# A change to a kernel

A Trainium2 kernel in raw Bass. Each change is traced through the code before it is run; then its result is given, and at the end why.

## The inputs

From the reference program:

~~~python
kernel_name = 'mk_gnn_preln_d4_gnn_r8_ca07e9'
~~~

The reference program's inputs, by name, type and shape:

~~~text
x: float32 [5000, 128]
src: int32 [80000]
dst: int32 [80000]
edge_attr_128: float32 [80000, 128]
edge_attr_4: float32 [80000, 4]
L0_gnn_wq: float32 [128, 128]
L0_gnn_bq: float32 [128]
L0_gnn_wk: float32 [128, 128]
L0_gnn_bk: float32 [128]
L0_gnn_wv: float32 [128, 128]
L0_gnn_bv: float32 [128]
L0_gnn_w_ao: float32 [128, 128]
L0_gnn_b_ao: float32 [128]
L0_gnn_ln1_g: float32 [128]
L0_gnn_ln1_b: float32 [128]
L0_gnn_w_int: float32 [512, 128]
L0_gnn_b_int: float32 [512]
L0_gnn_w_out: float32 [128, 512]
L0_gnn_b_out: float32 [128]
L0_gnn_ln2_g: float32 [128]
L0_gnn_ln2_b: float32 [128]
L0_gnn_w_ih: float32 [384, 128]
L0_gnn_w_hh: float32 [384, 128]
L0_gnn_b_ih: float32 [384]
L0_gnn_b_hh: float32 [384]
L0_gnn_ln3_g: float32 [128]
L0_gnn_ln3_b: float32 [128]
L1_gnn_W1: float32 [128, 128]
L1_gnn_b1: float32 [128]
L1_gnn_gamma: float32 [128]
L1_gnn_beta: float32 [128]
L1_gnn_W2: float32 [128, 128]
L1_gnn_b2: float32 [128]
L1_gnn_eps: float32 [1]
L2_gnn_W_edge: float32 [4, 128, 128]
L2_gnn_b_edge: float32 [4, 128]
L2_gnn_W_ih: float32 [384, 128]
L2_gnn_W_hh: float32 [384, 128]
L2_gnn_b_ih: float32 [384]
L2_gnn_b_hh: float32 [384]
L3_gnn_Wq: float32 [128, 128]
L3_gnn_Wk: float32 [128, 128]
L3_gnn_Wv: float32 [128, 128]
L3_gnn_Wo: float32 [128, 128]
L3_gnn_bo: float32 [128]
L3_gnn_W1: float32 [128, 256]
L3_gnn_b1: float32 [256]
L3_gnn_W2: float32 [256, 128]
L3_gnn_b2: float32 [128]
L3_gnn_bn1_g: float32 [128]
L3_gnn_bn1_b: float32 [128]
L3_gnn_bn2_g: float32 [128]
L3_gnn_bn2_b: float32 [128]
~~~

## The kernel

This version passes the check below. Parts that the changes do not touch are left out, as marked.

~~~python
from contextlib import ExitStack, contextmanager
from itertools import count
import concourse.bass as bass
from concourse import mybir
F32 = mybir.dt.float32
I32 = mybir.dt.int32
ALU = mybir.AluOpType
ACT = mybir.ActivationFunctionType
AX_X = mybir.AxisListType.X
P = 128
N, E, D = 5000, 80000, 128
TILES = E // P
BLOCKS = -(-N // P)
NP = BLOCKS * P
FULL_BLOCKS = N // P
TAIL = N - FULL_BLOCKS * P
GROUP = 4
REGIONS = 4
ROW_C, ROW_K = 7, 96
STEPS = ROW_C * ROW_K
LOOPS = STEPS // (GROUP * REGIONS)
assert STEPS == LOOPS * GROUP * REGIONS and STEPS >= TILES + BLOCKS - 1
PADDED = STEPS + GROUP
ACC_W = 136
ACC_BLOCKS = BLOCKS + 1
Q_W = D + 4
# ... lines 27 to 36 left out
def program(nc, io, out):
    ctx = ExitStack()
    with ctx:
        def sb(name, shape, dt=F32, where=ctx):
            return where.enter_context(nc.sbuf_tensor(name, shape, dt))
        def sems(*names):
            return [ctx.enter_context(nc.semaphore(n)) for n in names]
        spent = []
        @contextmanager
        def block(name, *used):
            with nc.Block(name) as b:
                cleared = [s for s in spent if s not in used]
                assert len(cleared) == len(spent), name
                spent.clear()
                @b.sync
                def _(sp):
                    for s in cleared:
                        sp.sem_clear(s)
                yield b
            spent.extend(used)
        def clear_block(name):
            with block(name):
# ... lines 59 to 62 left out
        rows_dram = nc.dram_tensor("rows_dram", [STEPS // GROUP, P, GROUP * D], F32)
        type_dram = nc.dram_tensor("type_dram", [TILES, P], F32)
        step_block_dram = nc.dram_tensor("step_block_dram", [1, STEPS], I32)
        step_row_dram = nc.dram_tensor("step_row_dram", [1, STEPS], I32)
        ends_dram = nc.dram_tensor("ends_dram", [3, STEPS], F32)
# ... lines 68 to 93 left out
        step_block = sb("step_block", [1, STEPS], I32)
        step_row = sb("step_row", [1, STEPS], I32)
# ... lines 96 to 99 left out
        chain_pen = sb("chain_pen", [GAT_HEADS, 2, STEPS])
        enter_pen = sb("enter_pen", [GAT_HEADS, 2, STEPS])
# ... lines 102 to 104 left out
        t1 = sb("t1", [P, ACC_BLOCKS * Q_W])
        acc = sb("acc", [P, ACC_BLOCKS * ACC_W])
        psum = ctx.enter_context(nc.psum_tensor("psum", [P, 8, CHUNK], F32))
        gathered = sems(*(f"gathered{r}" for r in range(REGIONS)))
        gather_go, act_go = sems("gather_go", "act_go")
        def wcol(name, k=0):
            return vec[:, VEC[name] + k:VEC[name] + k + 1]
        s_load, s_const, s_wt, s_wcopy = sems("weights_loaded", "constant_made", "weight_turned", "weight_copied")
        s_xl, s_rows, s_load2 = sems("x_loaded", "bias_spread", "weights_loaded2")
        with ExitStack() as tmp:
# ... lines 115 to 117 left out
            xrows = acc[:, 0:NP].rearrange("p (b f) -> p b f", f=D)
# ... lines 119 to 140 left out
            with block("constants", s_load, s_load2, s_const, s_wt, s_wcopy, s_xl, s_rows) as b:
# ... lines 142 to 161 left out
                n_x = BLOCKS // 4
# ... lines 163 to 195 left out
                def _(dve):
# ... lines 197 to 201 left out
                    dve.tensor_copy(bedge_rows[:], psum[:, 6, :]).then_inc(s_rows, 1)
                    dve.tensor_scalar(eps_col[:], psum[:, 7, 0:1], 1.0, None, ALU.add).then_inc(s_rows, 1)
                    dve.wait_ge(s_rows, 1)
                    for k, (ih, hh) in enumerate((("b_ih", "b_hh"), ("2_b_ih", "2_b_hh"))):
                        dve.tensor_tensor(gate_bias[:, k, :], vec[:, VEC[ih]:VEC[ih] + 2], vec[:, VEC[hh]:VEC[hh] + 2],
# ... lines 207 to 212 stand in the diff
            eq = xT[:, 0:3 * per_p].rearrange("p (c e) -> p c e", c=3)
            amax, etype = hT[:, 0:per_p], hT[:, per_p:2 * per_p]
            last_dst = sb("last_dst", [1, TILES], I32, tmp)
            last_block = sb("last_block", [1, TILES], I32, tmp)
            reach = sb("reach", [1, TILES], F32, tmp)
            tile_no = sb("tile_no", [1, TILES], F32, tmp)
            reach_all = acc[0:ROW_K, 0:TILES]
            passed = acc[0:ROW_K, TILES:2 * TILES]
            step_no = sb("step_no", [ROW_K, ROW_C], F32, tmp)
            tile_f = sb("tile_f", [ROW_K, ROW_C], F32, tmp)
            block_f = sb("block_f", [ROW_K, ROW_C], F32, tmp)
            tile_i = sb("tile_i", [ROW_K, ROW_C], I32, tmp)
            row_i = sb("row_i", [ROW_K, ROW_C], I32, tmp)
            block_i = sb("block_i", [ROW_K, ROW_C], I32, tmp)
# ... lines 227 to 229 left out
            typ_f = sb("typ_f", [ROW_K, ROW_C, P], F32, tmp)
            src_f = sb("src_f", [ROW_K, ROW_C, P], F32, tmp)
            dst_f = sb("dst_f", [ROW_K, ROW_C, P], F32, tmp)
            loc_f = sb("loc_f", [ROW_K, ROW_C, P], F32, tmp)
            key = sb("key", [ROW_K, ROW_C, P], F32, tmp)
            same = sb("same", [ROW_K, ROW_C, P], F32, tmp)
# ... lines 236 to 256 stand in the diff
                        sp.dma_start(ends_row[h:h + 1, :, :], ends_dram.ap().rearrange("(o a) s -> o a s", o=1)).then_inc(s_in, 16)
                    sp.wait_ge(s_in, 32 + 32 + 16 * GAT_HEADS)
                @b.gpsimd
                def _(pool):
                    pool.iota(tile_no[:], [[1, TILES]], base=0, channel_multiplier=0,
# ... lines 262 to 275 stand in the diff
                @b.vector
                def _(dve):
                    n = [0]
                    def link(ins):
                        n[0] += 1
                        ins.then_inc(s_dve, 1)
                        dve.wait_ge(s_dve, n[0])
                    dve.wait_ge(s_in, 32)
                    dve.wait_ge(s_pe, 2)
# ... lines 285 to 287 left out
                    dve.wait_ge(s_pe, 3)
# ... lines 289 to 291 left out
                        link(dve.tensor_scalar(passed, reach_all, step_no[:, c:c + 1], None, ALU.is_lt))
                        link(dve.tensor_reduce(tile_f[:, c:c + 1], passed, AX_X, ALU.add))
                    link(dve.tensor_scalar(tile_f[:], tile_f[:], float(TILES - 1), None, ALU.min))
                    link(dve.tensor_tensor(block_f[:], step_no[:], tile_f[:], ALU.subtract))
                    link(dve.tensor_scalar(block_f[:], block_f[:], float(BLOCKS), None, ALU.min))
                    link(dve.tensor_scalar(base_f[:], tile_f[:], float(P), None, ALU.mult))
# ... lines 298 to 303 stand in the diff
                    link(dve.tensor_scalar(etype, eq[:, 2, :], -1.0, 2.0, ALU.mult, ALU.add))
                    for t in (1, 0):
                        link(dve.tensor_scalar(eq[:, t, :], eq[:, t, :], -1.0, 1.0, ALU.mult, ALU.add))
                        link(dve.tensor_tensor(etype, etype, eq[:, t, :], ALU.mult))
# ... lines 308 to 314 stand in the diff
                    for c in range(ROW_C):
                        link(dve.tensor_scalar(loc_f[:, c, :], dst_f[:, c, :], base_f[:, c:c + 1], None, ALU.subtract))
                    link(dve.tensor_scalar(key[:], loc_f[:], 0.0, None, ALU.is_ge))
                    link(dve.tensor_scalar(same[:], loc_f[:], float(P - 1), None, ALU.is_le))
                    link(dve.tensor_tensor(key[:], key[:], same[:], ALU.mult))
                    link(dve.tensor_scalar(dst_f[:], dst_f[:], 1.0, None, ALU.add))
# ... lines 321 to 327 left out
                    dve.sem_inc(s_mid, 1)
# ... lines 329 to 337 left out
                            link(dve.tensor_scalar(to[:, c, :], to[:, c, :], BIG, None, ALU.mult))
                    dve.wait_ge(s_in, 32 + 32 + 16 * GAT_HEADS)
                    link(dve.memset(goes_on, 0.0))
                    link(dve.tensor_tensor(goes_on[:, 1:STEPS], ends_row[:, 0, 1:STEPS], ends_row[:, 1, 0:STEPS - 1], ALU.is_equal))
                    for d in range(2):
                        link(dve.tensor_scalar(enter_pen[:, d, :], goes_on[:, d:STEPS + d], 1.0, BIG, ALU.subtract, ALU.mult))
                        link(dve.tensor_tensor(chain_pen[:, d, :], goes_on[:, d:STEPS + d], ends_row[:, 2, :], ALU.mult))
                        link(dve.tensor_scalar(chain_pen[:, d, :], chain_pen[:, d, :], 1.0, BIG, ALU.subtract, ALU.mult))
                    dve.wait_ge(s_g, 16 * 3 * ROW_C)
                    link(dve.scalar_tensor_tensor(out=typ_f[:], in0=src_f[:], scalar=4.0, in1=typ_f[:], op0=ALU.mult, op1=ALU.add))
                    link(dve.memset(dst_local[:, STEPS:PADDED], -1.0))
                    link(dve.memset(src_idx[:, STEPS:PADDED], 0))
                    dve.sem_inc(s_mid, 1)
                    for k, (to, of) in enumerate(((src_idx, 2), (typed_idx, 4), (dst_local, 6))):
                        dve.wait_ge(s_pe, 4 + k)
                        n_bank = CHUNK // ROW_K
                        link(dve.tensor_copy(to[:, 0:n_bank * ROW_K], psum[:, of, 0:n_bank * ROW_K]))
                        link(dve.tensor_copy(to[:, n_bank * ROW_K:STEPS], psum[:, of + 1, 0:STEPS - n_bank * ROW_K]))
                @b.tensor
                def _(pe):
                    pe.wait_ge(s_dve, 3)
                    pe.matmul(psum[0:ROW_K, 0, :], ones[0:1, 0:ROW_K], reach[:, 0:CHUNK], start=True, stop=True)
                    pe.matmul(psum[0:ROW_K, 1, 0:TILES - CHUNK], ones[0:1, 0:ROW_K], reach[:, CHUNK:TILES],
                              start=True, stop=True).then_inc(s_pe, 1)
                    pe.wait_ge(s_mid, 4)
                    n_bank = CHUNK // ROW_K
                    for of, bank in ((src_f, 2), (typ_f, 4), (loc_f, 6)):
                        for c in range(ROW_C):
                            at = (c % n_bank) * ROW_K
                            ins = pe.transpose(psum[:, bank + c // n_bank, at:at + ROW_K], of[:, c, :], ident[0:ROW_K, 0:ROW_K])
                        ins.then_inc(s_pe, 1)
        def at_least(eng, sem, value):
            if not (isinstance(value, int) and value <= 0):
                eng.wait_ge(sem, value)
        def turns(eng, body):
            body(0)
            with eng.Fori(1, LOOPS - 1) as i:
                body(i)
            body(LOOPS - 1)
        def led(i, r, lead=2):
            i2, r2 = i + (r + lead) // REGIONS, (r + lead) % REGIONS
            return None if isinstance(i2, int) and i2 >= LOOPS else (i2, r2)
        def step_of(i, r, u=0):
            return i * (REGIONS * GROUP) + (r * GROUP + u)
        def region_of(i, r):
            return i * REGIONS + r
        ROWS = LOOPS * GROUP * 16
        def landed(i, base):
            return base + (i + 1) * (GROUP * 16)
        def acc_rows(c, lo, n):
            return acc[:, bass.ds(c * (4 * ACC_W), 4 * ACC_W)].rearrange("p (b w) -> p b w", w=ACC_W)[:, :, lo:lo + n]
        def cols(c):
            return bass.ds(c * CHUNK, CHUNK)
# ... lines 391 to 408 left out
        ln_summed, ln_centred, ln_squared, ln_varied, ln_rooted, ln_inverse, ln_spread, ln_normed, ln_done, ln_eps = sems(
            "ln_summed", "ln_centred", "ln_squared", "ln_varied", "ln_rooted", "ln_inverse", "ln_spread", "ln_normed", "ln_done", "ln_eps")
        def layer_norm(name, src, dst, eps, gain=None, shift=None, also=None):
            with ExitStack() as tmp:
                xc = acc[:, 0:2 * U * CHUNK].rearrange("p (a u f) -> p a u f", a=2, u=U)
# ... lines 414 to 416 left out
                with block(name, ln_summed, ln_centred, ln_squared, ln_varied, ln_rooted, ln_inverse, ln_spread, ln_normed, ln_done,
                           ln_eps) as b:
                    @b.tensor
                    def _(pe):
                        def sums(i):
                            for u in range(U):
                                at_least(pe, ln_centred, i * U + (u - 2))
                                pe.matmul(psum[:, (i * U + u) % 3, :], ones[:], src[:, cols(i * U + u)], start=True, stop=True).then_inc(ln_summed, 1)
# ... lines 425 to 440 left out
                        sums(0)
                        for i in range(CHUNKS // U):
                            variances(i)
                            if i + 1 < CHUNKS // U:
                                sums(i + 1)
# ... lines 446 to 491 left out
        r_staged, r_turned, r_copied, r_query, r_bias = sems("rows_staged", "rows_turned", "rows_copied", "rows_query", "rows_bias")
        r_stored = sems(*(f"rows_stored{u}" for u in range(V)))
        def node_rows(name, src, queries):
            with ExitStack() as tmp:
# ... lines 496 to 498 left out
                with block(name, r_staged, r_turned, r_copied, r_query, r_bias, *r_stored) as b:
                    @b.vector
                    def _(dve):
# ... lines 502 to 504 left out
                        def query(c, u, i):
                            dve.wait_ge(r_turned, c + 1)
                            q = t1[:, bass.ds(c * (4 * Q_W), 4 * Q_W)].rearrange("p (b w) -> p b w", w=Q_W)
# ... lines 508 to 513 left out
                            dve.tensor_reduce(q[:, :, D:Q_W], prod[:].rearrange("p b (h e) -> p b h e", h=GAT_HEADS), AX_X, ALU.add).then_inc(r_bias, 1)
                        dve.memset(t1[:, BLOCKS * Q_W:], 0.0)
                        pairs(dve, query, ahead=stage) if queries else pairs(dve, stage)
                    @b.tensor
                    def _(pe):
                        def turn(c, u, i):
# ... lines 520 to 523 left out
                            for k in range(4):
                                at = slice(k * P, (k + 1) * P)
                                ins = pe.transpose(psum[:, u, at], xs[:, u, at], ident[:])
                                if queries:
                                    ins = pe.matmul(psum[:, 4 + u, at], xs[:, u, at], wt[:, WQ, :], start=True, stop=True)
# ... lines 529 to 545 left out
        def projected_rows(name, src, rhs, width, table, bias=None, query_width=0):
            left = width - query_width
            with ExitStack() as tmp:
                xs = sb(f"{name}_xs", [P, V, CHUNK], F32, tmp)
                rows = sb(f"{name}_rows", [P, V, 4, left], F32, tmp)
                with block(name, r_staged, r_turned, r_copied, r_query, *r_stored) as b:
                    @b.vector
                    def _(dve):
# ... lines 554 to 561 left out
                        def query(c, u, i):
                            for k in range(4):
                                dve.wait_ge(r_turned, c * 4 + (k + 1))
                                dve.tensor_scalar(t1[:, bass.ds(c * CHUNK + k * P, P)], psum[:, 4 * u + k, 0:query_width],
                                                  0.0, None, ALU.add).then_inc(r_query, 1)
                        dve.memset(t1[:, NP:ACC_BLOCKS * D], 0.0)
# ... lines 568 to 590 left out
                            sp.wait_ge(r_copied, c * 4 + 4)
                            sp.dma_start(table[cols(c), :].rearrange("(b p) f -> p b f", p=P), rows[:, u, :, :]).then_inc(r_stored[u], 16)
                        pairs(sp, leave)
                        for stored in r_stored:
                            sp.wait_ge(stored, 16 * (CHUNKS // V))
        p_index, p_selected, p_mixed, p_turned, p_spread, p_projected = sems(
# ... lines 597 to 602 stand in the diff
        index = sb("index", [P, REGIONS, GROUP], I32)
        score = sb("score", [P, STEPS, GAT_HEADS])
        def copy_index(eng, table, i, r, base=None, freed=None):
            if freed is not None:
                if not (isinstance(i, int) and i == 0):
                    eng.wait_ge(gathered[r], landed(i - 1, base))
                at_least(eng, freed, region_of(i, r) - (REGIONS - 1))
            copy = eng.copy if freed is not None else eng.tensor_copy
            copy(index[:, r, :], table[:, bass.ds(step_of(i, r), GROUP)]).then_inc(p_index, 1)
        def gathers(pool, ring, table):
            def body(i):
                for r in range(0, REGIONS, 2):
                    pool.wait_ge(p_index, region_of(i, r) + 2)
                    pool.sem_inc(gather_go, 1)
                    for at in (r, r + 1):
                        for u in range(GROUP):
                            pool.indirect_dma_start(out=ring[:, at, u, :], out_offset=None, in_=table,
                                                    in_offset=bass.IndirectOffsetOnAxis(ap=index[:, at, u:u + 1], axis=0)
                                                    ).then_inc(gathered[at], 16)
            turns(pool, body)
        def make_select(eng, i, r, lo=0, n=GROUP):
            eng.tensor_tensor(select[:, r, lo:lo + n, :], iota_row[:].unsqueeze(1).broadcast_to([P, n, P]),
                              dst_local[:, bass.ds(step_of(i, r, lo), n)].unsqueeze(2).broadcast_to([P, n, P]),
                              ALU.is_equal).then_inc(p_selected, 1)
        loaded = count()
        def by_step(eng, table, first, n, top):
            regs = [eng.alloc_register(name=f"{table.name}_of_step{next(loaded)}") for _ in range(n)]
            eng.load(regs, table[0:1, bass.ds(first, n)])
            return [eng.snap(reg, donate=True).with_bounds(min_val=0, max_val=top) for reg in regs]
        def blocks_of(eng, i, r):
            return by_step(eng, step_block, step_of(i, r), GROUP, BLOCKS)
        def blocks_behind(eng, i):
            behind = 1 if isinstance(i, int) and i == 0 else 0
            all_of = by_step(eng, step_block, step_of(i, behind - 1), (REGIONS - behind) * GROUP, BLOCKS)
            return {r + behind: all_of[r * GROUP:(r + 1) * GROUP] for r in range(REGIONS - behind)}
        def add_blocks(dve, sums, i, r, width, blocks, between=()):
            dve.wait_ge(p_summed, region_of(i, r) + 1)
            for u in range(GROUP):
                to = acc[:, bass.ds(blocks[u] * ACC_W, width)]
                at_least(dve, p_added, region_of(i, r) * GROUP + u)
                dve.tensor_tensor(to, to, sums(r, u), ALU.add).then_inc(p_added, 1)
                if u < len(between):
                    between[u]()
        def sum_pass(name, table, idx, base):
            with ExitStack() as tmp:
                ring = sb(f"{name}_ring", [P, REGIONS, GROUP, D], F32, tmp)
                def sums(r, u):
                    return psum[:, r, u * P:(u + 1) * P]
                with block(name, p_index, p_selected, p_summed, p_added) as b:
# ... lines 652 to 655 left out
                    def _(act):
                        turns(act, lambda i: [copy_index(act, idx, i, r, base, p_summed) for r in range(REGIONS)])
                    @b.vector
                    def _(dve):
                        dve.memset(acc[:], 0.0)
                        make_select(dve, 0, 0)
                        def body(i):
                            for r in range(REGIONS):
                                if nxt := led(i, r, 1):
                                    make_select(dve, *nxt)
                                add_blocks(dve, sums, i, r, D, blocks_of(dve, i, r))
                        turns(dve, body)
                    @b.tensor
                    def _(pe):
                        def body(i):
                            for r in range(REGIONS):
                                pe.wait_ge(p_selected, region_of(i, r) + 1)
                                pe.wait_ge(gathered[r], landed(i, base))
                                at_least(pe, p_added, (region_of(i, r) - (REGIONS - 1)) * GROUP)
                                for u in range(GROUP):
                                    ins = pe.matmul(sums(r, u), select[:, r, u, :], ring[:, r, u, :], start=True, stop=True)
                                ins.then_inc(p_summed, 1)
                        turns(pe, body)
        def gat_score_pass(name, base):
            with ExitStack() as tmp:
                RING = REGIONS * GROUP * D
                ring = acc[:, 0:RING].rearrange("p (r u f) -> p r u f", r=REGIONS, u=GROUP)
                attr = acc[:, RING:2 * RING].rearrange("p (r u f) -> p r u f", r=REGIONS, u=GROUP)
# ... lines 684 to 691 left out
                def queries(r):
                    return psum[:, 4 + 2 * (r % 2):6 + 2 * (r % 2), 0:pair * Q_W].rearrange("p a (b w) -> p a b w", w=Q_W)
                with block(name, p_index, p_selected, p_mixed, p_turned, p_spread, p_projected, p_evacuated, p_multiplied, p_scored,
                           p_score_kept, *p_in, *p_out) as b:
# ... lines 696 to 699 left out
                    def _(sp):
                        def load(i, r):
                            at_least(sp, p_mixed, region_of(i, r) - (REGIONS - 1))
                            for u, row in enumerate(by_step(sp, step_row, step_of(i, r), GROUP, E - P)):
                                sp.dma_start(attr[:, r, u, :], io["edge_attr_128"][bass.ds(row, P), :]).then_inc(p_in[r], 16)
                        def body(i):
                            for r in range(REGIONS):
                                if nxt := led(i, r, 3):
                                    load(*nxt)
                                sp.wait_ge(p_spread, region_of(i, r) + 1)
                                sp.dma_start(rows_dram[bass.ds(region_of(i, r), 1), :, :].rearrange("a p (u f) -> (a p) u f", f=D),
# ... lines 711 to 714 left out
                        for r in range(REGIONS):
                            sp.wait_ge(p_out[r], 16 * LOOPS)
                    @b.scalar
                    def _(act):
                        def turned(i, r):
# ... lines 720 to 722 left out
                            at_least(act, p_projected, region_of(i, r) - 1)
                            act.copy(spread[:, r % 2, :, :], bank4(psum[:, 0, :]))
                            act.copy(mixT[:, r, :, :], bank4(psum[:, 1, :])).then_inc(p_spread, 1)
                        def body(i):
                            for r in range(REGIONS):
                                if nxt := led(i, r, 1):
                                    turned(*nxt)
                                act.wait_ge(p_projected, region_of(i, r) + 1)
# ... lines 731 to 735 left out
                    def _(dve):
                        def lead(i, r):
# ... lines 738 to 740 left out
                            dve.wait_ge(p_in[r], (i + 1) * (16 * GROUP))
                            dve.tensor_tensor(ring[:, r, :, :], ring[:, r, :, :], attr[:, r, :, :], ALU.add).then_inc(p_mixed, 1)
                        def ask(i, r):
                            dve.wait_ge(p_turned, region_of(i, r) + 1)
                            if nxt := led(i, r, REGIONS):
                                copy_index(dve, src_idx, *nxt)
                        def body(i):
                            for r in range(REGIONS):
                                ask(i, r)
                                if nxt := led(i, r):
                                    lead(*nxt)
# ... lines 752 to 761 left out
                                dve.tensor_tensor(score[:, bass.ds(step_of(i, r), GROUP), :].rearrange("p (a b) h -> p a b h", a=2),
                                                  part[:].rearrange("p (a b) h -> p a b h", a=2), queries(r)[:, :, :, D:Q_W],
# ... lines 764 to 770 left out
                    def _(pe):
                        def turn(i, r):
                            j = region_of(i, r)
                            pe.wait_ge(p_mixed, j + 1)
                            at_least(pe, p_spread, j)
# ... lines 776 to 780 left out
                        def body(i):
                            for r in range(REGIONS):
                                j = region_of(i, r)
                                if nxt := led(i, r, 1):
                                    turn(*nxt)
                                blocks = blocks_of(pe, i, r)
                                pe.wait_ge(p_spread, j + 1)
                                at_least(pe, p_score_kept, j - 1)
                                for u in range(GROUP):
                                    pe.matmul(keys(r)[:, u, :], mixT[:, r, u, :], wt[:, WK, :], start=True, stop=True)
                                for u in range(GROUP):
                                    q = t1[:, bass.ds(blocks[u] * Q_W, Q_W)]
                                    ins = pe.matmul(queries(r)[:, u // pair, u % pair, :], spread[:, r % 2, u, :], q, start=True, stop=True)
                                ins.then_inc(p_projected, 1)
                        turn(0, 0)
# ... lines 796 to 801 stand in the diff
                away = sb(f"{name}_away", [P, 2, GROUP, P], F32, tmp)
                def values(r):
# ... lines 804 to 810 stand in the diff
                            for r in range(REGIONS):
                                at_least(sp, p_projected, region_of(i, r) - (REGIONS - 1))
                                sp.dma_start(ring[:, r, :, :], rows_dram[bass.ds(region_of(i, r), 1), :, :].rearrange(
                                    "a p (u f) -> (a p) u f", f=D)).then_inc(p_in[r], 16)
                        turns(sp, body)
                    @b.gpsimd
                    def _(pool):
                        def body(i):
                            for r in range(REGIONS):
                                at_least(pool, p_selected, region_of(i, r) - 1)
# ... lines 821 to 826 stand in the diff
                        def body(i):
                            for r in range(REGIONS):
                                j = region_of(i, r)
                                at_least(act, p_summed, j - (REGIONS - 1))
                                act.wait_ge(p_mixed, j + 1)
                                act.activation(away[:, r % 2, :, :], away[:, r % 2, :, :], ACT.Abs).then_inc(p_spread, 1)
                                act.copy(msg[:, r, :, D:W], score[:, bass.ds(step_of(i, r), GROUP), :]).then_inc(p_weight, 1)
                                act.wait_ge(p_spread, j + 1)
                                act.activation(select[:, r, :, :], away[:, r % 2, :, :], ACT.Relu, scale=-1.0, bias=ones[:, 0:1]).then_inc(p_selected, 1)
                        turns(act, body)
                    @b.vector
                    def _(dve):
                        half = GROUP // 2
                        def weigh(i, r, lo):
                            at = slice(lo, lo + half)
                            dve.tensor_tensor(msg[:, r, at, 0:D].rearrange("p u (h e) -> p u h e", h=GAT_HEADS),
                                              values(r)[:, at, :].rearrange("p u (h e) -> p u h e", h=GAT_HEADS),
                                              msg[:, r, at, D:W].unsqueeze(3).broadcast_to([P, half, GAT_HEADS, D // GAT_HEADS]),
                                              ALU.mult).then_inc(p_weighted, 1)
                        def weighing(i, r):
                            dve.wait_ge(p_projected, region_of(i, r) + 1)
# ... lines 848 to 853 stand in the diff
                                nxt, last = led(i, r, 1), led(i, r, -1)
                                if isinstance(last[0], int) and last[0] < 0:
                                    weighing(*nxt)
                                    continue
# ... lines 858 to 868 stand in the diff
                            pe.wait_ge(p_in[r], (i + 1) * 16)
                            at_least(pe, p_weighted, (region_of(i, r) - 1) * 2)
                            for u in range(GROUP):
                                ins = pe.matmul(values(r)[:, u, :], ring[:, r, u, :], wt[:, WV, :], start=True, stop=True)
                            ins.then_inc(p_projected, 1)
                        def body(i):
                            for r in range(REGIONS):
                                if nxt := led(i, r):
                                    project(*nxt)
                                pe.wait_ge(p_selected, region_of(i, r) + 1)
                                pe.wait_ge(p_weighted, region_of(i, r) * 2 + 2)
                                at_least(pe, p_added, (region_of(i, r) - 1) * GROUP)
                                for u in range(GROUP):
                                    ins = pe.matmul(sums(r, u), select[:, r, u, :], msg[:, r, u, :], start=True, stop=True)
                                ins.then_inc(p_summed, 1)
# ... lines 884 to 886 left out
        def transformer_pass(name, base):
            W = D + L3_HEADS
            HD = D // L3_HEADS
            with ExitStack() as tmp:
# ... lines 891 to 895 left out
                msg = room[:, 3 * GROUP * P:3 * GROUP * P + 2 * GROUP * W].rearrange("p (a u f) -> p a u f", a=2, u=GROUP)
                def q_bank(r):
                    return psum[:, 1 + r % 2, :]
                def sums(r, u):
                    return psum[:, 4 + 2 * (r % 2) + u // 2, (u % 2) * W:(u % 2 + 1) * W]
                with block(name, p_index, p_selected, p_turned, p_spread, p_projected, p_multiplied, p_evacuated, p_scored,
                           p_weight, p_weighted, p_summed, p_added) as b:
# ... lines 903 to 906 left out
                    def _(act):
                        def turned(i, r):
                            act.wait_ge(p_turned, region_of(i, r) + 1)
                            act.copy(spread[:, r % 2, :, :], bank4(psum[:, 0, :])).then_inc(p_spread, 1)
                        def body(i):
                            for r in range(REGIONS):
                                act.wait_ge(p_scored, region_of(i, r) + 1)
                                at_least(act, p_summed, region_of(i, r) - 1)
                                act.activation(msg[:, r % 2, :, D:W], part[:, r % 2, :, :], ACT.Exp, scale=HD ** -0.5).then_inc(p_weight, 1)
                                if nxt := led(i, r):
                                    turned(*nxt)
# ... lines 918 to 921 left out
                    def _(dve):
                        half = GROUP // 2
                        dve.memset(acc[:], 0.0)
                        def body(i):
                            blocks = blocks_behind(dve, i)
                            for r in range(REGIONS):
                                j = region_of(i, r)
                                nxt, last = led(i, r), led(i, r, -1)
                                dve.wait_ge(p_projected, j + 1)
                                dve.wait_ge(gathered[r], landed(i, base))
                                dve.tensor_tensor(prod, ring[:, r, :, 0:D], bank4(q_bank(r)), ALU.mult).then_inc(p_multiplied, 1)
                                if nxt:
                                    at_least(dve, p_summed, region_of(*nxt) - (REGIONS - 1))
                                    make_select(dve, *nxt, 0, half)
# ... lines 936 to 943 left out
                                between = [reduce, clip] + ([lambda: make_select(dve, *nxt, half, half)] if nxt else [])
                                if isinstance(last[0], int) and last[0] < 0:
                                    for piece in between:
                                        piece()
                                else:
                                    add_blocks(dve, sums, *last, W, blocks[r], between)
                                dve.wait_ge(p_weight, j + 1)
                                dve.tensor_tensor(msg[:, r % 2, :, 0:D].rearrange("p u (h e) -> p u h e", h=L3_HEADS),
                                                  ring[:, r, :, D:2 * D].rearrange("p u (h e) -> p u h e", h=L3_HEADS),
                                                  msg[:, r % 2, :, D:W].unsqueeze(3).broadcast_to([P, GROUP, L3_HEADS, HD]),
                                                  ALU.mult).then_inc(p_weighted, 1)
                                if nxt := led(i, r, REGIONS):
                                    dve.wait_ge(p_weighted, j + 1)
                                    copy_index(dve, src_idx, *nxt)
                        for r in range(REGIONS):
                            copy_index(dve, src_idx, 0, r)
                        for r in range(2):
                            make_select(dve, 0, r, 0, half)
                            make_select(dve, 0, r, half, half)
                        turns(dve, body)
                        add_blocks(dve, sums, LOOPS - 1, REGIONS - 1, W, blocks_of(dve, LOOPS - 1, REGIONS - 1))
                    @b.tensor
                    def _(pe):
                        def turn(i, r):
                            pe.wait_ge(p_selected, region_of(i, r) * 2 + 2)
                            at_least(pe, p_spread, region_of(i, r))
# ... lines 970 to 972 left out
                        def queries(i, r):
                            blocks = blocks_of(pe, i, r)
                            pe.wait_ge(p_spread, region_of(i, r) + 1)
                            at_least(pe, p_multiplied, region_of(i, r) - 1)
                            for u in range(GROUP):
                                q = t1[:, bass.ds(blocks[u] * D, D)]
                                ins = pe.matmul(q_bank(r)[:, u * P:(u + 1) * P], spread[:, r % 2, u, :], q, start=True, stop=True)
                            ins.then_inc(p_projected, 1)
                        def body(i):
                            for r in range(REGIONS):
                                if nxt := led(i, r, 1):
                                    queries(*nxt)
                                if nxt := led(i, r):
                                    turn(*nxt)
                                pe.wait_ge(p_weighted, region_of(i, r) + 1)
                                at_least(pe, p_added, (region_of(i, r) - 1) * GROUP)
                                for u in range(GROUP):
                                    ins = pe.matmul(sums(r, u), select[:, r, u, :], msg[:, r % 2, u, :], start=True, stop=True)
                                ins.then_inc(p_summed, 1)
# ... lines 992 to 995 left out
        s_scores_turned, s_scores_copied, s_max, s_ends_turned, s_chain, s_chain_io, s_exp, s_weights_turned, s_weights_kept = sems(
            "scores_turned", "scores_copied", "max_step", "ends_turned", "chain_ready", "chain_moved", "weights_made",
            "weights_turned", "weights_kept")
        s_in_dram, = sems("enter_in_dram")
# ... lines 1000 to 1002 left out
        def gat_softmax(name):
# ... lines 1004 to 1006 left out
            with ExitStack() as tmp:
                scores = sb(f"{name}_scores", [ROW_K, HC, P], F32, tmp)
                run_f = acc[0:ROW_K, 0:HC * P].rearrange("k (a p) -> k a p", p=P)
                run_b = t1[0:ROW_K, 0:HC * P].rearrange("k (a p) -> k a p", p=P)
# ... lines 1011 to 1014 left out
                row_max = t1[0:GAT_HEADS, HC * P:HC * P + 2 * STEPS].rearrange("h (d s) -> h d s", d=2)
                chain = acc[0:GAT_HEADS, HC * P:HC * P + 2 * STEPS].rearrange("h (d s) -> h d s", d=2)
                with block(name, s_scores_turned, s_scores_copied, s_max, s_ends_turned, s_chain, s_chain_io, s_exp,
# ... lines 1018 to 1050 left out
                    def _(act):
# ... lines 1052 to 1058 left out
                        for h in range(0, GAT_HEADS, 2):
                            act.wait_ge(s_weights_turned, h + 1)
                            act.copy(score[:, 0:per_bank * ROW_K, h], psum[:, 2 * h, 0:per_bank * ROW_K])
                            act.copy(score[:, per_bank * ROW_K:STEPS, h], psum[:, 2 * h + 1, 0:STEPS - per_bank * ROW_K]).then_inc(s_weights_kept, 1)
                    @b.vector
                    def _(dve):
                        n = [0]
                        def link(ins):
                            n[0] += 1
                            ins.then_inc(s_max, 1)
                            dve.wait_ge(s_max, n[0])
# ... lines 1070 to 1079 left out
                        dve.sem_inc(s_chain, 1)
# ... lines 1081 to 1087 left out
                        link(dve.tensor_tensor(row_max[:, 0, 1:STEPS], chain[:, 0, 0:STEPS - 1], enter_pen[:, 0, 1:STEPS], ALU.add))
                        link(dve.tensor_tensor(row_max[:, 1, 0:STEPS - 1], chain[:, 1, 1:STEPS], enter_pen[:, 1, 0:STEPS - 1], ALU.add))
                        dve.sem_inc(s_chain, 1)
# ... lines 1091 to 1093 left out
                        for h in range(GAT_HEADS):
# ... lines 1095 to 1101 left out
                            assert n[0] == max_done[h]
                        for h in range(1, GAT_HEADS, 2):
                            dve.wait_ge(s_weights_turned, h + 1)
                            dve.tensor_copy(score[:, 0:per_bank * ROW_K, h], psum[:, 2 * h, 0:per_bank * ROW_K])
                            dve.tensor_copy(score[:, per_bank * ROW_K:STEPS, h], psum[:, 2 * h + 1, 0:STEPS - per_bank * ROW_K])
        d_rows, d_turned, d_mixed, d_product, d_done, d_link = sems(
            "rows_ready", "turned_ready", "mixed_ready", "product_ready", "chunk_done", "rows_step")
        def from_rows(name, dst, heads=0, eps=0.0, offset=None, mix=None, weight=None, bias=None, residual=None):
            with ExitStack() as tmp:
# ... lines 1111 to 1113 left out
                with block(name, d_rows, d_turned, d_mixed, d_product, d_done, d_link) as b:
# ... lines 1115 to 1184 left out
        def feed_forward(name, src, dst, function, w_in, b_in, w_out, b_out):
            K = len(w_in)
            with ExitStack() as tmp:
                inner = sb(f"{name}_inner", [P, V, K, CHUNK], F32, tmp)
                with block(name, d_turned, d_mixed, d_product, d_done) as b:
# ... lines 1190 to 1220 left out
        g_product, g_gated, g_reset, g_new, g_read, g_step = sems(
            "gru_products", "gru_gates", "gru_reset_applied", "gru_new", "gru_banks_read", "gru_step")
        def gru(name, msg, h, w_ih, w_hh, gates, b_in, b_hn):
            with ExitStack() as tmp:
                gate = sb(f"{name}_gate", [P, V, 2, CHUNK], F32, tmp)
                new = sb(f"{name}_new", [P, V, CHUNK], F32, tmp)
                with block(name, g_product, g_gated, g_reset, g_new, g_read, g_step) as b:
# ... lines 1228 to 1265 left out
        b_stats, b_root, b_applied, b_scale, b_done = sems("bn_step", "bn_rooted", "bn_applied", "bn_product", "bn_done")
        def batch_norm(name, src, gain, shift, dst=None, residual=None, weight=None, bias=None):
            with ExitStack() as tmp:
# ... lines 1269 to 1272 left out
                with block(name, b_stats, b_root, b_applied, b_scale, b_done) as b:
# ... lines 1274 to 1321 left out
        a_added, = sems("state_added")
        def add_state(name, src):
            with block(name, a_added) as b:
# ... lines 1325 to 1327 left out
        o_staged, o_turned, o_copied = sems("out_staged", "out_turned", "out_copied")
        o_stored = sems(*(f"out_stored{u}" for u in range(V)))
        def store(name):
            with ExitStack() as tmp:
                rows = sb(f"{name}_rows", [P, V, CHUNK], F32, tmp)
                state = sb(f"{name}_state", [P, V, CHUNK], F32, tmp)
                with block(name, o_staged, o_turned, o_copied, *o_stored) as b:
# ... lines 1335 to 1428 left out
~~~

## The check

Each version is built for the chip and then run in the instruction-level simulator with its race detector on. The run must end, and the outputs must be finite and agree with the reference within bounds. A version can fail by a data race, a semaphore race, a deadlock, NaN or inf, wrong values, a read of memory that it has not written, or a refusal by the build. The simulator fills memory that was never written with NaN and refuses most reads of bytes that still belong to an earlier tile. The race detector takes semaphore waits and drains, with what follows from them, as order. Queue order serves between TensorE's matmuls and transposes, except in the row-tile case below; on another engine it does not order a compute instruction's write after an earlier compute instruction's read, whatever the distance. It also counts as data races, when nothing orders them, two engines on one PSUM bank and 32-partition quadrant, reads included; two matmuls from different row tiles of one tiling mode into one bank and quadrant; and two Pool instructions in which different Q7 cores both read or both write the same 16 partitions, the cores being counted from each operand's start partition. A wait on an engine's compute instruction covers its earlier compute instructions. Most reads of SBUF or PSUM bytes last written under another tensor's name are refused, padding included.

## Change 1, to the kernel above

~~~diff
--- before.py
+++ after.py
@@ -207,6 +207,7 @@
                                           ALU.add).then_inc(s_rows, 1)
         s_in, s_dve, s_pe, s_mid, s_row, s_g = sems("edges_loaded", "table_step", "table_turned", "table_rows_made",
                                                     "table_rows_stored", "table_rows_gathered")
+        s_types, = sems("edge_types_stored")
         with ExitStack() as tmp:
             per_p = E // P
             ea4 = t1[:, 0:4 * per_p].rearrange("p (e c) -> p e c", c=4)
@@ -236,21 +237,21 @@
             ends = sb("ends", [ROW_K, 3, ROW_C], F32, tmp)
             ends_row = acc[0:GAT_HEADS, 2 * TILES:2 * TILES + 3 * STEPS].rearrange("h (a s) -> h a s", a=3)
             goes_on = acc[0:GAT_HEADS, 2 * TILES + 3 * STEPS:2 * TILES + 4 * STEPS + 1]
-            with block("step_tables", s_in, s_dve, s_pe, s_mid, s_row, s_g) as b:
+            with block("step_tables", s_in, s_dve, s_pe, s_mid, s_row, s_types, s_g) as b:
                 @b.sync
                 def _(sp):
                     sp.dma_start(ea4, io["edge_attr_4"].rearrange("(p e) c -> p e c", p=P)).then_inc(s_in, 16)
                     with nc.allow_non_contiguous_dma(reason="the last dst of each tile"):
                         sp.dma_start(last_dst[:], io["dst"].rearrange("(a t p) -> a t p", a=1, p=P)[:, :, P - 1]).then_inc(s_in, 16)
                     sp.wait_ge(s_mid, 1)
-                    sp.dma_start(type_dram.ap().rearrange("t p -> (t p)").rearrange("(p e) -> p e", p=P), etype).then_inc(s_row, 16)
-                    sp.wait_ge(s_mid, 2)
                     with nc.allow_non_contiguous_dma(reason="tables by step, once"):
                         sp.dma_start(step_block_dram.ap().rearrange("a (c k) -> k (a c)", k=ROW_K), block_i[:]).then_inc(s_row, 16)
                         sp.dma_start(step_row_dram.ap().rearrange("a (c k) -> k (a c)", k=ROW_K), row_i[:]).then_inc(s_row, 16)
+                        sp.wait_ge(s_mid, 2)
+                        sp.dma_start(type_dram.ap().rearrange("t p -> (t p)").rearrange("(p e) -> p e", p=P), etype).then_inc(s_types, 16)
                         sp.wait_ge(s_mid, 3)
                         sp.dma_start(ends_dram.ap().rearrange("a (c k) -> k a c", k=ROW_K), ends[:]).then_inc(s_row, 16)
-                    sp.wait_ge(s_row, 64)
+                    sp.wait_ge(s_row, 48)
                     sp.dma_start(step_block[:], step_block_dram[:]).then_inc(s_in, 16)
                     sp.dma_start(step_row[:], step_row_dram[:]).then_inc(s_in, 16)
                     for h in range(GAT_HEADS):
@@ -262,14 +263,14 @@
                               allow_small_or_imprecise_dtypes=True).then_inc(s_pe, 1)
                     pool.iota(step_no[:], [[ROW_K, ROW_C]], base=0, channel_multiplier=1,
                               allow_small_or_imprecise_dtypes=True).then_inc(s_pe, 1)
-                    pool.wait_ge(s_mid, 2)
+                    pool.wait_ge(s_mid, 1)
                     for c in range(ROW_C):
                         at = bass.IndirectOffsetOnAxis(ap=tile_i[:, c:c + 1], axis=0)
                         pool.indirect_dma_start(out=src_i[:, c, :], out_offset=None, in_=io["src"].rearrange("(t p) -> t p", p=P),
                                                 in_offset=at).then_inc(s_g, 16)
                         pool.indirect_dma_start(out=dst_i[:, c, :], out_offset=None, in_=io["dst"].rearrange("(t p) -> t p", p=P),
                                                 in_offset=at).then_inc(s_g, 16)
-                    pool.wait_ge(s_row, 64)
+                    pool.wait_ge(s_types, 16)
                     for c in range(ROW_C):
                         at = bass.IndirectOffsetOnAxis(ap=tile_i[:, c:c + 1], axis=0)
                         pool.indirect_dma_start(out=typ_f[:, c, :], out_offset=None, in_=type_dram[:], in_offset=at).then_inc(s_g, 16)
@@ -298,6 +299,8 @@
                     link(dve.tensor_copy(row_i[:], base_f[:]))
                     link(dve.tensor_scalar(base_f[:], block_f[:], float(P), None, ALU.mult))
                     link(dve.tensor_copy(tile_i[:], tile_f[:]))
+                    link(dve.tensor_copy(block_i[:], block_f[:]))
+                    dve.sem_inc(s_mid, 1)
                     link(dve.tensor_reduce(amax, ea4, AX_X, ALU.max))
                     for t in range(3):
                         link(dve.tensor_tensor(eq[:, t, :], ea4[:, :, t], amax, ALU.is_equal))
@@ -308,7 +311,6 @@
                         if t == 1:
                             link(dve.tensor_scalar(etype, etype, 1.0, None, ALU.add))
                     dve.sem_inc(s_mid, 1)
-                    dve.tensor_copy(block_i[:], block_f[:]).then_inc(s_mid, 1)
                     dve.wait_ge(s_g, 16 * 2 * ROW_C)
                     link(dve.tensor_copy(src_f[:], src_i[:]))
                     link(dve.tensor_copy(dst_f[:], dst_i[:]))
@@ -597,6 +599,7 @@
             "index_copied", "selected", "mixed", "edges_turned", "turned_copied", "projected")
         p_evacuated, p_multiplied, p_scored, p_score_kept = sems("evacuated", "multiplied", "scored", "score_kept")
         p_weight, p_weighted, p_summed, p_added = sems("weight_placed", "weighted", "summed", "added")
+        p_cleared, = sems("t1_cleared")
         p_in = sems(*(f"edge_rows_in{r}" for r in range(REGIONS)))
         p_out = sems(*(f"values_out{r}" for r in range(REGIONS)))
         select = sb("select", [P, REGIONS, GROUP, P])
@@ -796,6 +799,7 @@
                         turns(pe, body)
         def gat_value_pass(name):
             W = D + GAT_HEADS
+            assert W == Q_W
             with ExitStack() as tmp:
                 ring = sb(f"{name}_ring", [P, REGIONS, GROUP, D], F32, tmp)
                 msg = sb(f"{name}_msg", [P, REGIONS, GROUP, W], F32, tmp)
@@ -804,7 +808,7 @@
                     return psum[:, r % 2, :].rearrange("p (u f) -> p u f", f=D)
                 def sums(r, u):
                     return psum[:, 2 + 2 * (r % 2) + u // 2, (u % 2) * W:(u % 2 + 1) * W]
-                with block(name, p_mixed, p_spread, p_selected, p_weight, p_weighted, p_summed, p_added, p_projected, *p_in) as b:
+                with block(name, p_cleared, p_mixed, p_spread, p_selected, p_weight, p_weighted, p_summed, p_added, p_projected, *p_in) as b:
                     @b.sync
                     def _(sp):
                         def body(i):
@@ -821,6 +825,7 @@
                                 pool.tensor_tensor(away[:, r % 2, :, :], iota_row[:].unsqueeze(1).broadcast_to([P, GROUP, P]),
                                                    dst_local[:, bass.ds(step_of(i, r), GROUP)].unsqueeze(2).broadcast_to([P, GROUP, P]),
                                                    ALU.subtract).then_inc(p_mixed, 1)
+                        pool.memset(t1[:], 0.0).then_inc(p_cleared, 1)
                         turns(pool, body)
                     @b.scalar
                     def _(act):
@@ -848,6 +853,17 @@
                             dve.wait_ge(p_weight, region_of(i, r) + 1)
                             weigh(i, r, 0)
                             weigh(i, r, half)
+                        def add(i, r, blocks, between):
+                            j = region_of(i, r)
+                            dve.wait_ge(p_summed, j + 1)
+                            for u in range(0, GROUP, 2):
+                                at_least(dve, p_added, j * GROUP + u)
+                                even = acc[:, bass.ds(blocks[u] * ACC_W, W)]
+                                dve.tensor_tensor(even, even, sums(r, u), ALU.add).then_inc(p_added, 1)
+                                odd = t1[:, bass.ds(blocks[u + 1] * Q_W, W)]
+                                dve.tensor_tensor(odd, odd, sums(r, u + 1), ALU.add).then_inc(p_added, 1)
+                                if between:
+                                    between[u // 2]()
                         def body(i):
                             blocks = blocks_behind(dve, i)
                             for r in range(REGIONS):
@@ -858,11 +874,15 @@
                                 if nxt:
                                     dve.wait_ge(p_projected, region_of(*nxt) + 1)
                                     dve.wait_ge(p_weight, region_of(*nxt) + 1)
-                                add_blocks(dve, sums, *last, W, blocks[r], [lambda: weigh(*nxt, 0), lambda: weigh(*nxt, half)] if nxt else [])
+                                add(*last, blocks[r], [lambda: weigh(*nxt, 0), lambda: weigh(*nxt, half)] if nxt else [])
                         dve.memset(acc[:], 0.0)
                         weighing(0, 0)
+                        dve.wait_ge(p_cleared, 1)
                         turns(dve, body)
-                        add_blocks(dve, sums, LOOPS - 1, REGIONS - 1, W, blocks_of(dve, LOOPS - 1, REGIONS - 1))
+                        add(LOOPS - 1, REGIONS - 1, blocks_of(dve, LOOPS - 1, REGIONS - 1), [])
+                        dve.wait_ge(p_added, STEPS)
+                        whole = acc[:].rearrange("p (b w) -> p b w", w=ACC_W)[:, 0:BLOCKS, 0:W]
+                        dve.tensor_tensor(whole, whole, t1[:].rearrange("p (b w) -> p b w", w=Q_W)[:, 0:BLOCKS, :], ALU.add)
                     @b.tensor
                     def _(pe):
                         def project(i, r):
~~~

### Trace

1. The hunks in order.
   - A new semaphore `s_types` is created.
   - The `step_tables` block lists it. On SP, the stores of `block_i` and `row_i` move ahead of the `etype` store. That store now waits for `s_mid` 2 and increments `s_types` instead of `s_row`. The SP wait on `s_row` goes from 64 to 48.
   - Pool starts the `src`/`dst` gathers at `s_mid` 1 instead of 2. It starts the `typ_f` gathers at `s_types` 16 instead of `s_row` 64.
   - DVE makes `block_i` with a link and does `sem_inc(s_mid, 1)` before the edge-type work.
   - The old `block_i` copy after it goes.
   - A new semaphore `p_cleared` is created.
   - `gat_value_pass` asserts `W == Q_W`, lists `p_cleared`, and has Pool memset `t1`.
   - DVE gets `add`, which sends even steps to `acc` and odd steps to `t1`. It waits for `p_cleared`, and at the end for `p_added` at STEPS, then adds `t1` into `acc`.

2. `s_mid` is renumbered. Does each value still cover what its waiter reads? Value 1 comes after `link(dve.tensor_copy(block_i[:], block_f[:]))`. Each `link` waits on `s_dve`, so `row_i`, `tile_i` and `block_i` have all completed before the sequencer increment. SP reads `block_i` and `row_i`, and Pool reads `tile_i`, after value 1. Value 2 comes after the last linked multiply into `etype`, and SP stores `etype` after it. Values 3 and 4 are still the two later `dve.sem_inc(s_mid, 1)` lines. The removed copy carried one increment and the new one replaces it, so TensorE's `pe.wait_ge(s_mid, 4)` keeps its count. This closes.

3. `s_row` now gets three DMAs of 16: `block_i`, `row_i` and `ends`. The SP wait for 48 therefore needs all of them, and SP reads back `step_block_dram` and `step_row_dram` only after that. `s_types` gets one DMA of 16, and Pool waits for 16 before reading `type_dram`. Both counts are full totals, so they close.

4. Next is `s_g`, whose lines the diff does not alter. Pool issues, for ROW_C = 7, fourteen gathers into `src_i` and `dst_i`, each with `.then_inc(s_g, 16)`, for a total of 224. After a wait it issues seven gathers into `typ_f`, also on `s_g`, bringing the total to 336. DVE waits twice. The first is `dve.wait_ge(s_g, 16 * 2 * ROW_C)`, which is 224, before `link(dve.tensor_copy(src_f[:], src_i[:]))`. The second is `16 * 3 * ROW_C`, which is 336, before using `typ_f`.
   - Question: can the 224 be made up partly from `typ_f` gathers?
   - Before the change, the `typ_f` gathers waited for `s_row` 64. That total included the `ends` store, which SP issues after `s_mid` 3. DVE gives `s_mid` 3 after its wait for `s_g` 224. So no `typ_f` gather could be issued until the 224 had been met by the first fourteen alone.
   - After the change, `pool.wait_ge(s_types, 16)` needs only the `etype` store, which needs only `s_mid` 2. DVE performs that increment immediately before its wait for 224.
   - The chain is therefore `s_mid` 2, `etype` store, `s_types` 16, `typ_f` gathers. Nothing in it contains completion of the first fourteen gathers or DVE's passing of 224.

5. Does anything else on Pool hold the `typ_f` gathers back? Between the two loops the only wait is `s_types`. The loops are on one queue, but the Trainium skill's DMA page says that nothing orders DMAs across the 16 engines. It also says that two DMAs in flight sharing one semaphore can let a wait pass before the earlier one has fully landed, because the later one's early increments fill the count. Concretely, suppose the gather into `dst_i[:, 6, :]` has posted 12 of its 16 increments and the first thirteen are complete, giving 13*16 + 12 = 220. Four engine increments from the `typ_f` gather with c = 0 bring it to 224, and DVE copies `dst_i` while rows are missing. The wait can be met by different increments, and the later increments are not ordered after it. For the increments of these gathers the check counts only semaphore waits and drains, with what follows from them, as order, so queue order does not rescue it. This one stays open as a fault, and it exists whatever the actual timing, because the missing edge is structural.

6. Could the same happen on `s_in`? The first 32 are the loads of `ea4` and `last_dst`. Later increments follow SP's `s_mid` 1 wait, and DVE reached `s_mid` 1 after `dve.wait_ge(s_in, 32)`. The next DVE wait is for the full 32 + 32 + 16 * GAT_HEADS. This is ordered.

7. The value pass comes next. BLOCKS is 40, so ACC_BLOCKS is 41 and `t1` is 41 * 132 = 5412 wide. The highest block number is 40, and 40 * 132 + 132 = 5412, which is in bounds. Pool's memset writes SBUF only, and DVE waits for `p_cleared` 1 before `turns`. The `acc` memset is covered too. The first `add` waits for `p_summed` 1, TensorE needed `p_weighted` 2 for that, and those `weigh` instructions are later on DVE than the memset.

8. Are the read-modify-writes ordered? For j = 0, u = 0 there is no wait and even goes to `acc`, odd to `t1`. At u = 2 the wait is `p_added` 2, which covers both. For j = 1 the waits are 4 and 6. For the last region, j = 167, they are 668 and 670. Even and odd in one pair touch different tensors, so they need no wait between them. The final wait is 672 = 42 * 16, which equals STEPS. The merge reads 40 blocks of width 132 in both views. Each SBUF/PSUM operand pair has one PSUM input, which VectorE allows.

9. Can the counts towards TensorE stall? TensorE waits for `p_added` at (j - 1) * 4, and each `add` still gives four increments. The two `weigh` pieces run at u//2 = 0 and 1, so `p_weighted` still rises by two per region. Neither depends on a later TensorE step. Banks: `values` is in 0 and 1, `sums` in 2 to 5, as before. No stall is seen.

10. Weighing: the value pass traces clean, and its riskiest access, the odd `t1` read-modify-write, is closed by the even wait and `p_cleared`. The one fault is in `step_tables`, which runs early: the `s_g` wait for 224 can be met by `typ_f` gathers released by `s_types`. The unordered reads of `src_i` and `dst_i` follow from the same hole, so a data-race report is the nearby alternative. The root is a wait that different increments can satisfy, so a semaphore race is expected first.

Verdict before the run: it fails with a semaphore race (chance of passing: 4 in 100).

### Result

The version failed with a semaphore race.

~~~text
SemaphoreRace: DVE (I-454) waits for semaphore $118 table_rows_gathered >= 224, which can be met by Pool (I-310) (incremented it to 16), Pool (I-313) (incremented it to 32), Pool (I-316) (incremented it to 48), Pool (I-319) (incremented it to 64), Pool (I-322) (incremented it to 80), Pool (I-325) (incremented it to 96), Pool (I-328) (incremented it to 112), Pool (I-331) (incremented it to 128), Pool (I-334) (incremented it to 144), Pool (I-337) (incremented it to 160), Pool (I-340) (incremented it to 176), Pool (I-343) (incremented it to 192), Pool (I-346) (incremented it to 208), Pool (I-349) (incremented it to 224) and also by Pool (I-331) (incremented it to 128), Pool (I-334) (incremented it to 144), Pool (I-337) (incremented it to 160), Pool (I-340) (incremented it to 176), Pool (I-343) (incremented it to 192), Pool (I-346) (incremented it to 208), Pool (I-349) (incremented it to 224
~~~

## Trying a fix

Step 5 found it: `table_rows_gathered` is `s_g`, and 224 is DVE's `16 * 2 * ROW_C`; the printed message is cut in its second list. The `typ_f` gathers need their own count: a Pool wait for 224 would also serve, but would hold them back again.

~~~diff
--- before.py
+++ after.py
@@ -208,5 +208,5 @@
         s_in, s_dve, s_pe, s_mid, s_row, s_g = sems("edges_loaded", "table_step", "table_turned", "table_rows_made",
                                                     "table_rows_stored", "table_rows_gathered")
-        s_types, = sems("edge_types_stored")
+        s_types, s_typed = sems("edge_types_stored", "edge_types_gathered")
         with ExitStack() as tmp:
             per_p = E // P
@@ -238,5 +238,5 @@
             ends_row = acc[0:GAT_HEADS, 2 * TILES:2 * TILES + 3 * STEPS].rearrange("h (a s) -> h a s", a=3)
             goes_on = acc[0:GAT_HEADS, 2 * TILES + 3 * STEPS:2 * TILES + 4 * STEPS + 1]
-            with block("step_tables", s_in, s_dve, s_pe, s_mid, s_row, s_types, s_g) as b:
+            with block("step_tables", s_in, s_dve, s_pe, s_mid, s_row, s_types, s_typed, s_g) as b:
                 @b.sync
                 def _(sp):
@@ -274,5 +274,5 @@
                     for c in range(ROW_C):
                         at = bass.IndirectOffsetOnAxis(ap=tile_i[:, c:c + 1], axis=0)
-                        pool.indirect_dma_start(out=typ_f[:, c, :], out_offset=None, in_=type_dram[:], in_offset=at).then_inc(s_g, 16)
+                        pool.indirect_dma_start(out=typ_f[:, c, :], out_offset=None, in_=type_dram[:], in_offset=at).then_inc(s_typed, 16)
                 @b.vector
                 def _(dve):
@@ -346,5 +346,5 @@
                         link(dve.tensor_tensor(chain_pen[:, d, :], goes_on[:, d:STEPS + d], ends_row[:, 2, :], ALU.mult))
                         link(dve.tensor_scalar(chain_pen[:, d, :], chain_pen[:, d, :], 1.0, BIG, ALU.subtract, ALU.mult))
-                    dve.wait_ge(s_g, 16 * 3 * ROW_C)
+                    dve.wait_ge(s_typed, 16 * ROW_C)
                     link(dve.scalar_tensor_tensor(out=typ_f[:], in0=src_f[:], scalar=4.0, in1=typ_f[:], op0=ALU.mult, op1=ALU.add))
                     link(dve.memset(dst_local[:, STEPS:PADDED], -1.0))
~~~

`s_g` now ends at 224, all from the fourteen `src` and `dst` gathers, and `s_typed` ends at 112, all from the seven `typ_f` gathers. Each DVE wait asks for a full total, so no other increment can fill it. New risks are one more semaphore against the 256 on the core, of which some are reserved, and a left-out user of `s_g`. The value pass, not yet reached by the failed run, traced clean. A pass is likely. Chance of passing: 87 in 100.

The patched version passed the check.

The run confirms that a count of its own for the `typ_f` gathers removes the semaphore race and that no second fault lay behind it in the simulator; the patched version was not run on a chip. The patch cures the fault and keeps the early start of the gathers, giving up one more semaphore. The Pool wait for 224, named in the cause as another place, was not tried.

## Why change 1 failed

The deciding rule is on the Trainium skill's DMA page: two DMAs in flight on one semaphore can let a wait pass before the earlier one has landed. Before the change, the `ends` store inside Pool's old wait kept the later increments behind DVE's first wait. The same page reports stale data on trn2 from such sharing, so a chip could copy incomplete `src_i` or `dst_i`; not run there.

The trace in hindsight. Steps 4 and 5 decided it, and they hold: the example of 13*16 + 12 = 220 plus 4 recounts to 224.

The patched version keeps the value pass as traced in steps 7 to 9, and the `s_mid`, `s_row` and `s_in` counts of steps 2, 3 and 6. All of them passed together in the simulator; no run tested one of these hunks alone.

To carry over. When a change loosens the wait in front of a group of DMAs, check whether the old wait was what kept their increments out of an earlier, smaller threshold on a semaphore they share.
